# Dense-head attention scores rebuilt on full-height contractions with per-head masked queries, plus a semaphore for the attention residual and revised waits around the shared PSUM banks

A Trainium2 kernel in raw Bass, reviewed for correctness before it was run.

## The reference

~~~python
import numpy as np
import jax
import jax.numpy as jnp
def _softmax(x, axis=-1):
    return jax.nn.softmax(x, axis=axis)
def _gelu(x):
    return jax.nn.gelu(x, approximate=True)
def _silu(x):
    return jax.nn.silu(x)
def _sigmoid(x):
    return jax.nn.sigmoid(x)
def _layernorm(x, axis=-1, eps=1e-05):
    m = jnp.mean(x, axis=axis, keepdims=True)
    v = jnp.var(x, axis=axis, keepdims=True)
    return (x - m) / jnp.sqrt(v + eps)
def _scatter_add(tgt, idx, src, axis=0):
    return tgt.at[idx].add(src)
def _segment_sum(src, seg, n):
    return jax.ops.segment_sum(src, seg, n)
kernel_name = 'mk_macaron_d1_jaxref_r8_d56d55'
def setup_inputs(seed: int=0):
    np.random.seed(seed)
    _w = jnp.asarray
    def _L0_attn_setup():
        import jax, jax.numpy as jnp
        import numpy as np
        import math
        N_EMBD = 128
        N_HEAD = 16
        BLOCK_SIZE = 128
        B, T = (4, 128)
        key = jax.random.key(seed)
        ks = jax.random.split(key, 7)
        C = N_EMBD
        return {'x': jax.random.normal(ks[0], (B, T, C), dtype=jnp.float32), 'Wqk': jax.random.normal(ks[1], (C, 2 * C), dtype=jnp.float32) * 0.02, 'bqk': jnp.zeros((2 * C,), dtype=jnp.float32), 'Wgate': jax.random.normal(ks[2], (C, N_HEAD), dtype=jnp.float32) * 0.02, 'bgate': jnp.zeros((N_HEAD,), dtype=jnp.float32), 'Wproj': jax.random.normal(ks[3], (C, C), dtype=jnp.float32) * 0.02, 'bproj': jnp.zeros((C,), dtype=jnp.float32)}
    _L0_attn_in = _L0_attn_setup()
    def _L0_ffn_setup():
        import jax, jax.numpy as jnp
        import numpy as np
        B, T, D, E = (4, 128, 128, 8)
        HD = 4 * D
        key = jax.random.key(seed)
        k1, k2, k3, k4 = jax.random.split(key, 4)
        std = 0.5 * D ** (-0.5)
        bound = 3.0 ** 0.5 * std
        x = jax.random.normal(k1, (B, T, D), dtype=jnp.float32)
        router_w = jax.random.normal(k2, (E, D), dtype=jnp.float32) * 0.02
        expert_fc = jax.random.uniform(k3, (E, D, HD), dtype=jnp.float32, minval=-bound, maxval=bound)
        expert_proj = jax.random.normal(k4, (E, D, HD), dtype=jnp.float32) * 0.02
        return {'x': x, 'router_w': router_w, 'expert_fc': expert_fc, 'expert_proj': expert_proj}
    _L0_ffn_in = _L0_ffn_setup()
    _d = {'L0_attn_x': _L0_attn_in['x'], 'L0_attn_Wqk': _L0_attn_in['Wqk'], 'L0_attn_bqk': _L0_attn_in['bqk'], 'L0_attn_Wgate': _L0_attn_in['Wgate'], 'L0_attn_bgate': _L0_attn_in['bgate'], 'L0_attn_Wproj': _L0_attn_in['Wproj'], 'L0_attn_bproj': _L0_attn_in['bproj'], 'L0_ffn_router_w': _L0_ffn_in['router_w'], 'L0_ffn_expert_fc': _L0_ffn_in['expert_fc'], 'L0_ffn_expert_proj': _L0_ffn_in['expert_proj']}
    _x0 = _d['L0_attn_x']
    _d['L0_attn_x'] = jax.random.normal(jax.random.fold_in(jax.random.key(seed), 1), (8, 512, 128), dtype=_x0.dtype)
    del _x0
    return _d
def reference(L0_attn_x, L0_attn_Wqk, L0_attn_bqk, L0_attn_Wgate, L0_attn_bgate, L0_attn_Wproj, L0_attn_bproj, L0_ffn_router_w, L0_ffn_expert_fc, L0_ffn_expert_proj):
    def _L0_attn_ref(x, Wqk, bqk, Wgate, bgate, Wproj, bproj):
        import jax, jax.numpy as jnp
        import numpy as np
        import math
        N_EMBD = 128
        N_HEAD = 16
        BLOCK_SIZE = 128
        B, T = (4, 128)
        Bx, Tx, C = x.shape
        H = N_HEAD
        D = C // H
        windows = jnp.array([max(4, BLOCK_SIZE // 2 ** h) for h in range(H)], dtype=jnp.int32)
        qk = x @ Wqk + bqk
        q, k = jnp.split(qk, 2, axis=-1)
        v = k
        q = q.reshape(Bx, Tx, H, D).transpose(0, 2, 1, 3)
        k = k.reshape(Bx, Tx, H, D).transpose(0, 2, 1, 3)
        v = v.reshape(Bx, Tx, H, D).transpose(0, 2, 1, 3)
        i = jnp.arange(Tx)[:, None]
        j = jnp.arange(Tx)[None, :]
        mask = (j <= i)[None] & (j > i - windows[:, None, None])
        att = jnp.einsum('bhtd,bhsd->bhts', q, k) * (1.0 / math.sqrt(D))
        att = jnp.where(mask[None], att, -jnp.inf)
        att = jax.nn.softmax(att, axis=-1)
        out = jnp.einsum('bhts,bhsd->bhtd', att, v)
        combined = out.transpose(0, 2, 1, 3)
        gates = jax.nn.softmax(x @ Wgate + bgate, axis=-1)
        gated = (combined * gates[..., None]).reshape(Bx, Tx, C)
        return gated @ Wproj + bproj
    def _L0_ffn_ref(x, router_w, expert_fc, expert_proj):
        import jax, jax.numpy as jnp
        import numpy as np
        B, T, D, E = (4, 128, 128, 8)
        HD = 4 * D
        logits = jnp.einsum('btd,ed->bte', x, router_w)
        probs = jax.nn.softmax(logits, axis=-1)
        expert_ids = jnp.argmax(probs, axis=-1)
        mask = jax.nn.one_hot(expert_ids, E, dtype=x.dtype)
        h = jnp.einsum('btd,edh->ebth', x, expert_fc)
        h = jnp.square(jax.nn.relu(h))
        out_e = jnp.einsum('ebth,edh->ebtd', h, expert_proj)
        output = jnp.einsum('ebtd,bte->btd', out_e, mask)
        return output
    x = L0_attn_x
    x = x + 0.5 * _L0_ffn_ref(_layernorm(x, axis=-1), L0_ffn_router_w, L0_ffn_expert_fc, L0_ffn_expert_proj)
    x = x + _L0_attn_ref(_layernorm(x, axis=-1), L0_attn_Wqk, L0_attn_bqk, L0_attn_Wgate, L0_attn_bgate, L0_attn_Wproj, L0_attn_bproj)
    x = x + 0.5 * _L0_ffn_ref(_layernorm(x, axis=-1), L0_ffn_router_w, L0_ffn_expert_fc, L0_ffn_expert_proj)
    return x
_drawn_inputs = setup_inputs
def setup_inputs(seed=0):
    import zlib
    import numpy as np
    out = dict(_drawn_inputs(seed))
    spreads = {'L0_attn_bqk': (0.0, 0.8), 'L0_attn_bgate': (0.0, 0.8), 'L0_attn_bproj': (0.0, 0.1)}
    factors = {'L0_attn_Wqk': 8.0, 'L0_attn_Wgate': 8.0, 'L0_attn_Wproj': 8.0}
    for name, (base, spread) in spreads.items():
        noise = np.random.default_rng([zlib.crc32(name.encode()), seed]).standard_normal(out[name].shape)
        drawn = base * np.exp(spread * noise) if base else spread * noise
        out[name] = jnp.asarray(drawn.astype(out[name].dtype))
    for name, factor in factors.items():
        out[name] = (out[name] * factor).astype(out[name].dtype)
    return out
~~~

## The kernel before

This version failed with a data race:

~~~text
PsumBankConflict: PSUM bank conflict (core 0): PE WRITE(bank0) and the earlier PE WRITE(bank0) both use PSUM bank 0, partitions 0-31, and nothing orders them: the earlier instruction is PE instruction #540 and engine PE is only synchronized with PE instructions through #538. PSUM collision: two Tensor Engine matmuls from different row tiles (stationary operands at SBUF partitions 0 and 32, tiling mode 32x128) write the same PSUM bank quadrant (partitions 0-127 and 0-127) without ordering. The PE array runs different row tiles of one tiling mode concurrently; on trn2 this is NRT error 1004 (PSUM_COLLISION) at 4 or more fp32 columns per matmul and silently wrong sums at 1-2 columns. Order the two with a semaphore wait, or put them on different banks. (neuron-cc's scheduler fences such pairs, in a pass concourse does not run; Tile serializes the accesses to each PSUM bank.)
Prior Instruction I-3411 :  PE Matmult out=[dt.float32@bank0_set:[[512, 128], [1, 128]]] in=[dt.float32@kT_set:[[1024, 8], [1, 128]], dt.float32@qT_set:[[1024, 8], [1, 128]]] start_tensor_calc=False stop_tensor_calc=False tile_size=(32, 128) tile_position=(0, 0) 
Current Instruction I-3412 :  PE Matmult out=[dt.float32@bank0_set+128:[[512, 128], [1, 128]]] in=[dt.float32@kT_set+32768:[[1024, 8], [1, 128]], dt.float32@qT_set+32768:[[1024, 8], [1, 128]]] start_tensor_calc=False stop_tensor_calc=False tile_size=(32, 128) tile_position=(32, 0) 
~~~

Parts that the change does not touch are left out, as marked.

~~~python
import concourse.bass as bass
from concourse import mybir
from contextlib import ExitStack
B, T, C = 8, 512, 128
N_TILES = B * T // 128
N_HEADS, HEAD = 16, 8
WINDOWS = [max(4, 128 // 2 ** h) for h in range(N_HEADS)]
DENSE = 4
LIGHT = N_HEADS - DENSE
LC = LIGHT * HEAD
SHIFTS = 4
E, HID = 8, 512
KT = HID // 128
HALVES = 2
TH = N_TILES // HALVES
BH = B // HALVES
NBH = TH + E - 1
NB = HALVES * NBH
SCALE = HEAD ** -0.5
EPS = 1e-5
BIG = 1e30
QKG = 2 * C + N_HEADS
PAD = 8
PREV = [min(w, 128) for w in WINDOWS[:DENSE]]
SCORE_AT = []
for h in range(DENSE):
    SCORE_AT.append((h // 2, 0 if h % 2 == 0 else 128 + PREV[h - 1]))
BANK_COLS = [sum(128 + PREV[h] for h in (0, 1)), sum(128 + PREV[h] for h in (2, 3))]
CONST = {"ident": 128, "below": 128, "mask_first": DENSE * 128, "mask_rest": sum(BANK_COLS),
         "light_mask": 4 * LIGHT * 8, "first_of_ties": E, "block_no": NBH, "full_blocks": TH}
CONST_AT, _at = {}, 0
for _n, _w in CONST.items():
    CONST_AT[_n] = (_at, _at + _w)
    _at += _w
CONST_COLS = _at
def macaron(nc, x_in, w_qkg, b_qkg, w_q4, w_k4, b_q4, b_k4, w_proj, b_proj, w_router, w_fc, w_out, consts, out):
    f32, bf16, i32, u32 = mybir.dt.float32, mybir.dt.bfloat16, mybir.dt.int32, mybir.dt.uint32
    ALU, ACT, AX = mybir.AluOpType, mybir.ActivationFunctionType, mybir.AxisListType
    ds = bass.ds
    ctx = ExitStack()
    with ctx:
        def sb(name, shape, dt=f32):
            return ctx.enter_context(nc.sbuf_tensor(name, shape, dt))
        def sem(name):
            return ctx.enter_context(nc.semaphore(name))
        bank = [ctx.enter_context(nc.psum_tensor(f"bank{i}", [128, 512], f32)) for i in range(8)]
        x = sb("x", [128, N_TILES, C])
        xn = sb("xn", [128, N_TILES, C])
        yg = sb("yg", [128, N_TILES, C])
        sq = sb("sq", [128, TH, C])
        rowsum = sb("rowsum", [128, N_TILES])
        var = sb("var", [128, N_TILES])
        rstd = sb("rstd", [128, N_TILES])
        newton = sb("newton", [128, TH])
        fc = sb("fc", [128, E, HID])
        wo = sb("wo", [128, E, KT, C])
        wqkg = sb("wqkg", [128, QKG])
        bqkg = sb("bqkg", [128, QKG])
        wq4 = sb("wq4", [128, 128])
        wk4 = sb("wk4", [128, 128])
        bq4 = sb("bq4", [128, 1])
        bk4 = sb("bk4", [128, 1])
        wproj = sb("wproj", [128, C])
        bproj = sb("bproj", [128, C])
        wr = sb("wr", [128, E])
        cst = sb("cst", [128, CONST_COLS])
        ones = sb("ones", [128, 128])
        identb = sb("identb", [128, 128], bf16)
        maskb = sb("maskb", [128, DENSE * 128 + sum(BANK_COLS)], bf16)
        def const(name):
            a, b = CONST_AT[name]
            return cst[:, a:b]
        ident = const("ident")
        xnT = sb("xnT", [128, 2, 4 * 128])
        top = sb("top", [128, TH])
        top2 = sb("top2", [128, TH])
# ... lines 77 to 84 left out
        blk_end = sb("blk_end", [128, E])
        base = sb("base", [128, E])
        place = sb("place", [128, E, TH])
        slot_e = sb("slot_e", [128, TH, E])
        slot_f = sb("slot_f", [128, TH])
        slot = sb("slot", [128, N_TILES], i32)
        past = sb("past", [1, NBH, E])
        expert_f = sb("expert_f", [1, NBH])
        expert = sb("expert", [1, NB], i32)
        xs = sb("xs", [128, 2, C])
        xT = sb("xT", [128, 2, 128])
        r = sb("r", [128, 2, HID])
        hT = sb("hT", [128, 2, KT, 128])
        ys = sb("ys", [128, 2, C])
        xb = sb("xb", [128, 4, C])
        qT = sb("qT", [128, 2, 512])
        kT = sb("kT", [128, 2, 512])
        qkg = sb("qkg", [128, 2, 4, QKG])
        ks = sb("ks", [128, 2, 4, SHIFTS, LC])
        ks4 = sb("ks4", [128, 2, 4, SHIFTS, HEAD])
        prod = sb("prod", [128, 4, SHIFTS, LC])
        prod4 = sb("prod4", [128, 4, SHIFTS, HEAD])
        sc = sb("sc", [128, 4, LIGHT, 8])
        scm = sb("scm", [128, 4, LIGHT, 8])
        lmax = sb("lmax", [128, 4, LIGHT])
        pl = sb("pl", [128, 4, LIGHT, 8])
        osh = sb("osh", [128, 4, LC])
        o4 = sb("o4", [128, 4, HEAD])
        dmax = sb("dmax", [128, 4, DENSE])
        nmax = sb("nmax", [128, 4, DENSE])
        P = sb("P", [128, 2, DENSE, 256])
        PT = sb("PT", [128, 2, DENSE, 2, 128])
# ... lines 117 to 126 left out
        rows_d = nc.dram_tensor("rows_d", [NB * 128, C], f32, kind="Internal")
        y_d = nc.dram_tensor("y_d", [NB * 128, C], f32, kind="Internal")
        k_d = nc.dram_tensor("k_d", [PAD + B * T, LC], f32, kind="Internal")
# ... lines 130 to 172 left out
        ks_s = [sem(f"shifted_keys_loaded{u}") for u in range(2)]
        s_s = sem("dense_scores_ready")
        nmax_s = sem("dense_max_ready")
        p_s = sem("dense_probs_ready")
        pt_s = sem("dense_probs_transposed")
        ptc_s = sem("dense_probs_copied")
        pv_s = sem("dense_outputs_ready")
        lsc_s = sem("light_scores_ready")
        lp_s = sem("light_probs_ready")
        gl_s = sem("gate_logits_ready")
        ge_s = sem("gates_ready")
        gated_s = sem("gated_ready")
        gp_s = sem("gated_transposed")
        gT_s = sem("gated_copied")
        proj_s = sem("projection_ready")
        out_s = sem("output_stored")
        def span(h):
            return slice(h * TH, (h + 1) * TH)
        def shifted(j, u, k):
            q, v = j + (u + k) // 2, (u + k) % 2
            return q, v, q * 2 + v
        block = ctx.enter_context(nc.Block())
        @block.sync
        def _(sp):
            for h in range(HALVES):
                sp.dma_start(x[:, span(h), :], x_v[:, span(h), :]).then_inc(x_in_s[h], 16)
                if h == 0:
                    sp.dma_start(cst[:, :], consts).then_inc(const_s, 16)
                    sp.dma_start(wr[:, :], w_router).then_inc(route_w_s, 16)
            sp.wait_ge(cleared_s, 1)
            for h in range(HALVES):
                sp.dma_start(rows_d[h * NBH * 128:(h + 1) * NBH * 128, :].rearrange("(p n) c -> p n c", p=128),
                             yg[:, 0:NBH, :]).then_inc(zero_s, 16)
            sp.dma_start(k_d[0:PAD, :], yg[0:PAD, 0, 0:LC]).then_inc(zero_s, 16)
            sp.dma_start(fc[:, :, :], w_fc.rearrange("e d h -> d e h")).then_inc(ffn_w_s, 16)
# ... lines 208 to 213 left out
            def load(f, j, u):
                _, v, b = shifted(j, u, 0)
                sp.dma_start(xs[:, v, :], rows_d[ds(b * 128, 128), :]).then_inc(ld_s[v], 16)
            def store(f, j, u):
                _, v, b = shifted(j, u, 0)
                sp.wait_ge(y_s, b + (NB * f + 1))
                sp.dma_start(y_d[ds(b * 128, 128), :], ys[:, v, :]).then_inc(st_s[v], 16)
            def ffn(f):
                def step(j, u, load_ahead=True, store_back=True, scattered=0):
# ... lines 223 to 252 left out
            def keys(i, q, u):
                sp.wait_ge(qkg_s, i * 4 + 4)
                sp.dma_start(k_d[ds(i * T + PAD, T), :].rearrange("(t p) c -> p t c", p=128),
                             qkg[:, u, :, C + DENSE * HEAD:2 * C]).then_inc(kw_s, 16)
                sp.wait_ge(kw_s, i * 16 + 16)
                for s in range(SHIFTS):
# ... lines 259 to 275 left out
        def _(pool):
            pool.memset(yg[:, 0:NBH, :], 0.0).then_inc(cleared_s, 1)
            pool.memset(ones[:, :], 1.0).then_inc(cleared_s, 1)
            pool.memset(P[:, :, :, :], 0.0).then_inc(cleared_s, 1)
            pool.memset(sc[:, :, :, :], 0.0).then_inc(cleared_s, 1)
            def scatter(f, h):
                pool.wait_ge(slot_s, HALVES * f + h + 1)
                for t in range(h * TH, (h + 1) * TH):
                    pool.indirect_dma_start(
                        out=rows_d[:, :], out_offset=bass.IndirectOffsetOnAxis(ap=slot[:, t:t + 1].bitcast(u32), axis=0),
                        in_=xn[:, t, :], in_offset=None).then_inc(scat_s[h], 16)
            def gather(f, h):
                for u in range(2):
# ... lines 289 to 295 left out
            def squares(h):
# ... lines 297 to 299 left out
                pool.tensor_tensor(x[:, span(h), :], x[:, span(h), :],
                                   bproj[:, :].unsqueeze(1).to_broadcast([128, TH, C]), ALU.add).then_inc(bias_s, 1)
            pool.wait_ge(zero_s, 48)
            scatter(0, 0)
# ... lines 304 to 313 left out
        def _(act):
# ... lines 315 to 324 left out
            def route(f, h):
                for g in range(BH):
# ... lines 327 to 330 left out
                    act.activation(xnT[:, n % 2, :], bank[6][:, :], ACT.Copy).then_inc(rt_xT_s, 1)
            def ffn_step(f, j, u, first=True, mid=True, last=True):
                _, _, b = shifted(j, u, 0)
                n = b + NB * f
# ... lines 335 to 347 left out
                if last:
# ... lines 349 to 352 left out
                    act.activation(ys[:, v, :], bank[4][:, 0:128], ACT.Copy).then_inc(y_s, 1)
            def ffn(f, mid_at=None, mid_work=None):
                act.wait_ge(px_s, NB * f + 1)
                act.activation(xT[:, 0, :], bank[5][:, 0:128], ACT.Copy).then_inc(xT_s, 1)
# ... lines 357 to 365 left out
                    mid_work()
                    lo = mid_at
                with act.Fori(lo, NB // 2 - 1) as j:
                    ffn_step(f, j, 0)
                    ffn_step(f, j, 1)
                ffn_step(f, NB // 2 - 1, 0)
                ffn_step(f, NB // 2 - 1, 1, first=False)
                ffn_step(f, NB // 2, 0, first=False)
                ffn_step(f, NB // 2, 1, first=False, mid=False)
            def project(i, u, first):
                act.wait_ge(a_px_s, i + 1)
                if not first:
                    act.wait_ge(qkg_p_s, i * 4 - 4)
                act.activation(xnT[:, u, :], bank[5][:, :], ACT.Copy).then_inc(a_xT_s, 1)
                act.wait_ge(qk_s, i * 2 + 1)
                act.activation(qT[:, u, :], bank[6][:, :], ACT.Identity, bias=bq4[:, 0:1]).then_inc(qkT_s, 1)
                act.wait_ge(qk_s, i * 2 + 2)
                act.activation(kT[:, u, :], bank[7][:, :], ACT.Identity, bias=bk4[:, 0:1]).then_inc(qkT_s, 1)
            def dense_probs(i, t):
                act.wait_ge(nmax_s, i * 4 + (t + 1))
                for h in range(DENSE):
                    if t == 0:
                        s, p = bank[0][:, h * 128:(h + 1) * 128], P[:, 0, h, 128:256]
                    else:
                        k, a0 = SCORE_AT[h]
                        w = 128 + PREV[h]
                        s, p = bank[k][:, a0:a0 + w], P[:, t % 2, h, 256 - w:256]
                    act.activation(p, s, ACT.Exp, bias=nmax[:, t, h:h + 1], scale=SCALE,
                                   accum_out=den[:, t, h:h + 1]).then_inc(p_s, 1)
            def copy_probs(i, t):
                for k in range(1 if t == 0 else 2):
                    act.wait_ge(pt_s, i * 7 + ((1 if t == 0 else 2 * t) + k))
                    if t == 0:
                        dst = PT[:, 0, :, 1, :]
                        src = bank[2][:, :].rearrange("p (h q) -> p h q", h=DENSE)
                    else:
                        dst = PT[:, t % 2, 2 * k:2 * k + 2, :, :].rearrange("p h a q -> p (h a q)")
                        src = bank[2 + k][:, :]
                    act.activation(dst, src, ACT.Copy).then_inc(ptc_s, 1)
            def attend(i, u, ahead):
                act.wait_ge(gl_s, i + 1)
# ... lines 407 to 410 left out
                act.wait_ge(lsc_s, i + 1)
                act.activation(pl[:, :, :, :], scm[:, :, :, :], ACT.Exp, scale=SCALE).then_inc(lp_s, 1)
                copy_probs(i, 1)
                dense_probs(i, 2)
# ... lines 415 to 436 left out
        def _(dve):
            steps = [0]
            def step(ins):
                steps[0] += 1
                ins.then_inc(step_s, 1)
                dve.wait_ge(step_s, steps[0])
            def centre(n, h):
                step(nc.vector.tensor_reduce(rowsum[:, span(h)], x[:, span(h), :], AX.X, ALU.add))
                nc.vector.scalar_tensor_tensor(
                    xn[:, span(h), :], rowsum[:, span(h)].unsqueeze(2).to_broadcast([128, TH, C]), -1.0 / C,
                    x[:, span(h), :], ALU.mult, ALU.add).then_inc(cent_s, 1)
            def spread(n, h):
                dve.wait_ge(sq_s, n + 1)
                nc.vector.tensor_reduce(var[:, span(h)], sq[:, :, :], AX.X, ALU.add).then_inc(var_s, 1)
                dve.wait_ge(var_s, n + 1)
                step(nc.vector.tensor_scalar(var[:, span(h)], var[:, span(h)], 1.0 / C, EPS, ALU.mult, ALU.add))
                step(nc.vector.tensor_scalar(rstd[:, span(h)].bitcast(i32), var[:, span(h)].bitcast(i32),
# ... lines 454 to 464 left out
            def route(f, h):
# ... lines 466 to 469 left out
                def along(ap):
                    return ap.unsqueeze(2).to_broadcast([128, TH, E])
                dve.wait_ge(logit_s, BH * (n + 1))
                step(nc.vector.tensor_reduce(top[:, :], logits, AX.X, ALU.max))
                step(nc.vector.tensor_tensor(tied[:, :, :], logits, along(top[:, :]), ALU.is_equal))
# ... lines 475 to 477 left out
                nc.vector.tensor_tensor(hot[:, :, :], tied[:, :, :], along(top2[:, :]),
                                        ALU.is_equal).then_inc(hot_s, 1)
                dve.wait_ge(rank_s, n + 1)
                step(nc.vector.tensor_copy(cnt[:, :, :], counts))
                flat = lambda a: a[:, :, :].rearrange("p e t -> p (e t)")
# ... lines 483 to 501 left out
                nc.vector.tensor_scalar(slot[:, span(h)], slot_f[:, :], float(h * NBH * 128), None,
                                        ALU.add).then_inc(slot_s, 1)
            def relu(f, j, u, settled=True):
                _, v, b = shifted(j, u, 0)
                n = b + NB * f
                dve.wait_ge(h_s, n + 1)
                if settled:
                    dve.wait_ge(rT_s, n - 1)
                nc.vector.tensor_scalar(r[:, v, :], bank[v][:, :], 0.0, None, ALU.max).then_inc(r_s, 1)
            def half_residual(f, h):
                dve.wait_ge(gath_s[h], 16 * TH * (f + 1))
                nc.vector.scalar_tensor_tensor(x[:, span(h), :], yg[:, span(h), :], 0.5, x[:, span(h), :],
                                               ALU.mult, ALU.add).then_inc(xres_s, 1)
                dve.wait_ge(xres_s, HALVES * f + h + 1)
            def ffn(f, mid_at=None, mid_work=None):
                relu(f, 0, 0, False)
                relu(f, 0, 1, False)
# ... lines 519 to 528 left out
            def normalise_batch(i, first):
                if not first:
                    dve.wait_ge(a_px_s, i)
                nc.vector.tensor_tensor(xb[:, :, :], xn[:, ds(i * 4, 4), :],
                                        rstd[:, ds(i * 4, 4)].unsqueeze(2).to_broadcast([128, 4, C]),
                                        ALU.mult).then_inc(xb_s, 1)
            def add_bias(i, u, t):
                dve.wait_ge(qkg_p_s, i * 4 + (t + 1))
                nc.vector.tensor_tensor(qkg[:, u, t, :], bank[5 + t % 3][:, 0:QKG], bqkg[:, :],
                                        ALU.add).then_inc(qkg_s, 1)
            def dense_max(i, t):
                dve.wait_ge(s_s, i * 4 + (t + 1))
                if t == 0:
                    step(nc.vector.tensor_reduce(dmax[:, t, :], bank[0][:, :].rearrange("p (h k) -> p h k", h=DENSE),
                                                 AX.X, ALU.max))
                else:
                    for h in range(DENSE):
                        k, a0 = SCORE_AT[h]
                        step(nc.vector.tensor_reduce(dmax[:, t, h:h + 1], bank[k][:, a0:a0 + 128 + PREV[h]],
                                                     AX.X, ALU.max))
                nc.vector.tensor_scalar(nmax[:, t, :], dmax[:, t, :], -SCALE, None, ALU.mult).then_inc(nmax_s, 1)
            def over_d(a):
                return a.unsqueeze(a.ndim).to_broadcast(list(a.shape) + [HEAD])
            def light_scores(i, q, u):
                lq = qkg[:, u, :, DENSE * HEAD:C]
                dve.wait_ge(ks_s[u], q * (32 * SHIFTS) + 32 * SHIFTS)
                nc.vector.tensor_tensor(prod[:, :, :, :], ks[:, u, :, :, :],
                                        lq.unsqueeze(2).to_broadcast([128, 4, SHIFTS, LC]), ALU.mult).then_inc(step_s, 1)
                step(nc.vector.tensor_tensor(prod4[:, :, :, :], ks4[:, u, :, :, :],
                                             lq[:, :, 0:HEAD].unsqueeze(2).to_broadcast([128, 4, SHIFTS, HEAD]), ALU.mult))
                steps[0] += 1
                dve.wait_ge(step_s, steps[0])
                for t in range(4):
                    nc.vector.tensor_reduce(
                        sc[:, t, :, SHIFTS:].rearrange("p h s -> p s h"),
                        prod[:, t, :, :].rearrange("p s (h d) -> p s h d", d=HEAD), AX.X, ALU.add).then_inc(step_s, 1)
                steps[0] += 4
                step(nc.vector.tensor_reduce(sc[:, :, 0, 0:SHIFTS], prod4[:, :, :, :], AX.X, ALU.add))
# ... lines 567 to 573 left out
            def gate_logits(i, u):
                g = qkg[:, u, :, 2 * C:]
                dve.wait_ge(qkg_s, i * 4 + 4)
                step(nc.vector.tensor_reduce(gmax[:, :], g, AX.X, ALU.max))
                nc.vector.tensor_tensor(gl[:, :, :], g, gmax[:, :].unsqueeze(2).to_broadcast([128, 4, N_HEADS]),
                                        ALU.subtract).then_inc(gl_s, 1)
            def light_outputs(i, u):
                dve.wait_ge(lp_s, i + 1)
                nc.vector.tensor_reduce(den[:, :, DENSE:], pl[:, :, :, :], AX.X, ALU.add).then_inc(step_s, 1)
                steps[0] += 1
                for s in range(SHIFTS):
# ... lines 585 to 589 left out
                nc.vector.tensor_reduce(osh[:, :, :], prod[:, :, :, :].rearrange("p t s c -> p t c s"), AX.X,
                                        ALU.add).then_inc(step_s, 1)
                steps[0] += 1
                step(nc.vector.tensor_reduce(o4[:, :, :], prod4[:, :, :, :].rearrange("p t s d -> p t d s"), AX.X, ALU.add))
                step(nc.vector.tensor_tensor(osh[:, :, 0:HEAD], osh[:, :, 0:HEAD], o4[:, :, :], ALU.add))
            def gate(i, u):
                dve.wait_ge(ge_s, i + 1)
                step(nc.vector.tensor_reduce(gsum[:, :], ge[:, :, :], AX.X, ALU.add))
                dve.wait_ge(p_s, i * 16 + 16)
                step(nc.vector.tensor_tensor(dg[:, :, :], den[:, :, :], gsum[:, :].unsqueeze(2).to_broadcast([128, 4, N_HEADS]),
                                             ALU.mult))
                step(nc.vector.reciprocal(rc[:, :, :], dg[:, :, :]))
                step(nc.vector.tensor_tensor(fac[:, :, :], ge[:, :, :], rc[:, :, :], ALU.mult))
                step(nc.vector.tensor_tensor(gated[:, :, DENSE * HEAD:].rearrange("p t (h d) -> p t h d", d=HEAD),
                                             osh[:, :, :].rearrange("p t (h d) -> p t h d", d=HEAD),
                                             over_d(fac[:, :, DENSE:]), ALU.mult))
                dve.wait_ge(pv_s, i * 4 + 4)
                nc.vector.tensor_tensor(gated[:, :, 0:DENSE * HEAD].rearrange("p t (h d) -> p t h d", d=HEAD),
                                        bank[4][:, 0:4 * DENSE * HEAD].rearrange("p (t h d) -> p t h d", t=4, d=HEAD),
                                        over_d(fac[:, :, 0:DENSE]), ALU.mult).then_inc(gated_s, 1)
            def attended(i, h):
                dve.wait_ge(proj_s, i + 1)
                dve.wait_ge(bias_s, h + 1)
                step(nc.vector.tensor_tensor(x[:, ds(i * 4, 4), :], bank[7][:, :].rearrange("p (t c) -> p t c", t=4),
                                             x[:, ds(i * 4, 4), :], ALU.add))
            def attend(i, q, u, ahead, h):
                gate_logits(i, u)
                dense_max(i, 0)
                dense_max(i, 1)
                light_scores(i, q, u)
                if ahead:
                    normalise_batch(i + 1, False)
                dense_max(i, 2)
                light_outputs(i, u)
                dense_max(i, 3)
                if ahead:
                    for t in range(4):
                        add_bias(i + 1, 1 - u, t)
                gate(i, u)
                attended(i, h)
            dve.wait_ge(const_s, 16)
            dve.wait_ge(cleared_s, 4)
            for h in range(HALVES):
                dve.wait_ge(x_in_s[h], 16)
                centre(h, h)
                spread(h, h)
                normalise(h)
                if h == 0:
                    pass
                route(0, h)
            ffn(0)
            dve.wait_ge(att_w_s, 16 * 8)
            for h in range(HALVES):
                half_residual(0, h)
                centre(2 + h, h)
                spread(2 + h, h)
            normalise_batch(0, True)
            for t in range(4):
                add_bias(0, 0, t)
            for i in range(B):
                attend(i, i // 2, i % 2, i + 1 < B, i // BH)
                if i == BH - 1:
                    centre(4, 0)
                    spread(4, 0)
                    normalise(0)
                if i == BH + 1:
                    route(1, 0)
            centre(5, 1)
            def second_route():
                spread(5, 1)
                normalise(1)
                route(1, 1)
            ffn(1, 4, second_route)
            for h in range(HALVES):
                half_residual(1, h)
        @block.tensor
        def _(pe):
            def route(f, h):
                n = HALVES * f + h
                pe.wait_ge(norm_s, n + 1)
                for g in range(BH):
                    m = n * BH + g
                    if m:
                        pe.wait_ge(rt_xT_s, m)
                    for t in range(4):
                        mm = pe.transpose(bank[6][:, t * 128:(t + 1) * 128], xn[:, h * TH + g * 4 + t, :], ident)
                    mm.then_inc(rt_px_s, 1)
                    pe.wait_ge(rt_xT_s, m + 1)
                    for t in range(4):
                        a = (g * 4 + t) * E
                        mm = pe.matmul(bank[7][:, a:a + E], xnT[:, m % 2, t * 128:(t + 1) * 128], wr[:, :],
                                       start=True, stop=True)
                    mm.then_inc(logit_s, 1)
            def rank(f, h):
                n = HALVES * f + h
# ... lines 685 to 688 left out
            def ffn_step(f, j, u, ahead=True, mid=True, r_back=1, y_back=1):
# ... lines 690 to 698 left out
                if mid:
                    pe.wait_ge(xT_s, n + 1)
                    if r_back == 1 and y_back != 3:
                        pe.wait_ge(r_s, n - 1)
                    pe.matmul(bank[v][:, :], xT[:, v, :], fc[:, ds(e, 1), :], start=True, stop=True).then_inc(h_s, 1)
                    experts[v] = e
                if r_back:
# ... lines 706 to 709 left out
                    for k in range(KT):
                        mm = pe.transpose(bank[2 + w][:, k * 128:(k + 1) * 128], r[:, w, k * 128:(k + 1) * 128], ident)
                    mm.then_inc(rT_s, 1)
                if y_back in (1, 2):
                    _, w, b2 = shifted(j, u, -2)
# ... lines 715 to 718 left out
                    for k in range(KT):
                        mm = pe.matmul(bank[4][:, 0:128], hT[:, w, k, :], wo[:, ds(e2, 1), k, :],
                                       start=(k == 0), stop=(k == KT - 1))
                    mm.then_inc(py_s, 1)
            experts = [None, None]
            def ffn(f, mid_at=None, mid_work=None):
                pe.wait_ge(ffn_w_s, 32)
                pe.wait_ge(ld_s[0], (NB // 2 * f + 1) * 16)
# ... lines 727 to 737 left out
                    lo = mid_at
                with pe.Fori(lo, NB // 2 - 1) as j:
                    ffn_step(f, j, 0)
                    ffn_step(f, j, 1)
                ffn_step(f, NB // 2 - 1, 0)
                ffn_step(f, NB // 2 - 1, 1, ahead=False)
                ffn_step(f, NB // 2, 0, ahead=False, mid=False)
                ffn_step(f, NB // 2, 1, ahead=False, mid=False, r_back=0)
            def transpose_batch(i):
                pe.wait_ge(xb_s, i + 1)
                for t in range(4):
                    mm = pe.transpose(bank[5][:, t * 128:(t + 1) * 128], xb[:, t, :], ident)
                mm.then_inc(a_px_s, 1)
            def project_dense(i, u):
                pe.wait_ge(a_xT_s, i + 1)
                for k, w in enumerate((wq4, wk4)):
                    pe.matmul(bank[6 + k][:, :], w[:, :], xnT[:, u, :], start=True, stop=True).then_inc(qk_s, 1)
            def project_tile(i, u, t):
                if t == 1:
                    pe.wait_ge(qkT_s, i * 2 + 1)
                if t == 2:
                    pe.wait_ge(qkT_s, i * 2 + 2)
                if t == 3:
                    pe.wait_ge(qkg_s, i * 4 + 1)
                pe.matmul(bank[5 + t % 3][:, 0:QKG], xnT[:, u, t * 128:(t + 1) * 128], wqkg[:, :],
                          start=True, stop=True).then_inc(qkg_p_s, 1)
            def scores(i, u, t, first):
                if t == 0:
                    pe.wait_ge(qkT_s, i * 2 + 2)
                if not (first and t == 0):
                    pe.wait_ge(p_s, i * 16 + t * 4)
                if t == 0:
                    pe.matmul(bank[0][:, :], identb[:, :], maskb[:, 0:DENSE * 128], start=True, stop=False)
                else:
                    a = DENSE * 128
                    for k in range(2):
                        pe.matmul(bank[k][:, 0:BANK_COLS[k]], identb[:, :], maskb[:, a:a + BANK_COLS[k]],
                                  start=True, stop=False)
                        a += BANK_COLS[k]
                for h in range(DENSE):
                    rows = slice(32 * h, 32 * h + HEAD)
                    if t == 0:
                        k, a0, w = 0, h * 128, 128
                        last = h == DENSE - 1
                    else:
                        (k, a0), w = SCORE_AT[h], 128 + PREV[h]
                        last = h % 2 == 1
                    mm = pe.matmul(bank[k][:, a0:a0 + w], qT[rows, u, t * 128:(t + 1) * 128],
                                   kT[rows, u, (t + 1) * 128 - w:(t + 1) * 128], start=False, stop=last)
                mm.then_inc(s_s, 1)
            def turn_probs(i, t, first):
                for k in range(1 if t == 0 else 2):
                    pe.wait_ge(p_s, i * 16 + (t * 4 + (4 if t == 0 else 2 * k + 2)))
                    if t:
                        pe.wait_ge(ptc_s, i * 7 + (2 * t - 1 + k - (0 if (t == 1 and k) else 0)) if not (t == 1 and k == 1)
                                   else i * 7 + 1)
                    for c in range(4):
                        if t == 0:
                            src = P[:, 0, c, 128:256]
                        else:
                            src = P[:, t % 2, 2 * k + c // 2, 128 * (c % 2):128 * (c % 2) + 128]
                        mm = pe.transpose(bank[2 + k][:, c * 128:(c + 1) * 128], src, ident)
                    mm.then_inc(pt_s, 1)
            def outputs(i, u, t):
                v0 = C
                pe.wait_ge(ptc_s, i * 7 + (2 * t + 1))
                for h in range(DENSE):
                    o = bank[4][:, t * DENSE * HEAD + h * HEAD:t * DENSE * HEAD + (h + 1) * HEAD]
                    v = slice(v0 + h * HEAD, v0 + (h + 1) * HEAD)
                    mm = pe.matmul(o, PT[:, t % 2, h, 1, :], qkg[:, u, t, v], start=True, stop=(t == 0))
                    if t:
                        mm = pe.matmul(o, PT[:, t % 2, h, 0, :], qkg[:, u, t - 1, v], start=False, stop=True)
                mm.then_inc(pv_s, 1)
            def finish(i):
                pe.wait_ge(gated_s, i + 1)
                for t in range(4):
                    mm = pe.transpose(bank[6][:, t * 128:(t + 1) * 128], gated[:, t, :], ident)
                mm.then_inc(gp_s, 1)
                pe.wait_ge(gT_s, i + 1)
                for t in range(4):
                    mm = pe.matmul(bank[7][:, t * 128:(t + 1) * 128], gT[:, t * 128:(t + 1) * 128], wproj[:, :],
                                   start=True, stop=True)
                mm.then_inc(proj_s, 1)
            def attend(i, u, ahead, first):
                pe.wait_ge(qkg_s, i * 4 + 4)
# ... lines 823 to 844 left out
            pe.wait_ge(const_s, 16)
            pe.wait_ge(cleared_s, 4)
            pe.wait_ge(route_w_s, 16)
            for h in range(HALVES):
                route(0, h)
                rank(0, h)
            ffn(0)
            pe.wait_ge(y_s, NB)
            pe.wait_ge(att_w_s, 16 * 8)
            pe.wait_ge(masks_s, 2)
            transpose_batch(0)
            project_dense(0, 0)
            for t in range(4):
                project_tile(0, 0, t)
            for i in range(B):
                if i:
                    pass
                attend(i, i % 2, i + 1 < B, i == 0)
                if i == BH + 1:
                    route(1, 0)
                    rank(1, 0)
            ffn(1, 4, lambda: (route(1, 1), rank(1, 1)))
def kernel(**inputs):
    import numpy as np
    import concourse.bacc as bacc
    from concourse import mybir as mb
    from concourse.bass_utils import run_bass_kernel_spmd as run
    a = {k.split("_", 1)[1]: np.ascontiguousarray(v) for k, v in inputs.items()}
    wqk, bqk = a["attn_Wqk"], a["attn_bqk"]
    def spread_heads(w):
        z = np.zeros((w.shape[0], 32 - HEAD), w.dtype)
        return np.concatenate([p for h in range(DENSE) for p in (w[:, h * HEAD:(h + 1) * HEAD], z)], axis=1)
    p = np.arange(128)
    key = np.arange(-128, 128)
    lag = p[:, None] - key[None, :]
    off = [np.where((lag >= 0) & (lag < w), 0.0, -BIG) for w in WINDOWS[:DENSE]]
    o = np.arange(7, -1, -1)
    light = np.zeros((128, 4, LIGHT, 8))
    light[:, :, 1:, :SHIFTS] = -BIG
    light[:, 0, :, :] = np.minimum(light[:, 0, :, :], np.where(p[:, None, None] < o[None, None, :], -BIG, 0.0))
    consts = {
        "ident": np.eye(128), "below": np.triu(np.ones((128, 128)), 1),
        "mask_first": np.concatenate([m[:, 128:] for m in off], axis=1),
        "mask_rest": np.concatenate([m[:, 128 - v:] for m, v in zip(off, PREV)], axis=1),
        "light_mask": light.reshape(128, -1),
        "first_of_ties": np.tile(np.arange(E, 0, -1), (128, 1)),
        "block_no": np.tile(np.arange(NBH), (128, 1)),
        "full_blocks": np.tile(128 * np.arange(TH), (128, 1)),
    }
    consts = np.concatenate([consts[n] for n in CONST], axis=1).astype(np.float32)
    arrays = {
        "x": a["attn_x"],
        "w_qkg": np.concatenate([wqk, a["attn_Wgate"]], axis=1),
        "b_qkg": np.concatenate([bqk, a["attn_bgate"]])[None, :],
        "w_q4": spread_heads(wqk[:, :C]), "w_k4": spread_heads(wqk[:, C:]),
        "b_q4": spread_heads(bqk[None, :C]).reshape(128, 1), "b_k4": spread_heads(bqk[None, C:]).reshape(128, 1),
        "w_proj": a["attn_Wproj"], "b_proj": a["attn_bproj"][None, :],
        "w_router": a["ffn_router_w"].T, "w_fc": a["ffn_expert_fc"],
        "w_out": a["ffn_expert_proj"].transpose(0, 2, 1), "consts": consts,
    }
    arrays = {k: np.ascontiguousarray(v) for k, v in arrays.items()}
    nc = bacc.Bacc("TRN2", target_bir_lowering=False, num_devices=1)
    args = [nc.dram_tensor(f"in_{n}", v.shape, mb.dt.from_np(v.dtype), kind="ExternalInput").ap() for n, v in arrays.items()]
    out = nc.dram_tensor("out_rows", (B, T, C), mb.dt.float32, kind="ExternalOutput").ap()
    macaron(nc, *args, out)
    r = run(nc, [{f"in_{n}": v for n, v in arrays.items()}], core_ids=[0])
    return r.results[0]["out_rows"]
~~~

## The change

The four dense heads used to contract over 8 rows at partitions 0, 32, 64 and 96, which put different PE row tiles into one PSUM bank. ScalarE now writes four copies of the transposed queries, each masked by a 0/1 column of `head_rows` and given only its own head's bias, so every score matmul contracts over all 128 partitions against the shared `kT`. A new semaphore `att_s` reports that VectorE has read the projection out of bank 7, so PE can reuse that bank safely. The wait in `turn_probs` is restated so that at t=2 and t=3 it names exactly the copy that last read the bank.

~~~diff
--- before.py
+++ after.py
@@ -26,9 +26,9 @@
 for h in range(DENSE):
     SCORE_AT.append((h // 2, 0 if h % 2 == 0 else 128 + PREV[h - 1]))
 BANK_COLS = [sum(128 + PREV[h] for h in (0, 1)), sum(128 + PREV[h] for h in (2, 3))]
 CONST = {"ident": 128, "below": 128, "mask_first": DENSE * 128, "mask_rest": sum(BANK_COLS),
-         "light_mask": 4 * LIGHT * 8, "first_of_ties": E, "block_no": NBH, "full_blocks": TH}
+         "light_mask": 4 * LIGHT * 8, "first_of_ties": E, "block_no": NBH, "full_blocks": TH, "head_rows": DENSE}
 CONST_AT, _at = {}, 0
 for _n, _w in CONST.items():
     CONST_AT[_n] = (_at, _at + _w)
     _at += _w
@@ -57,9 +57,9 @@
         wqkg = sb("wqkg", [128, QKG])
         bqkg = sb("bqkg", [128, QKG])
         wq4 = sb("wq4", [128, 128])
         wk4 = sb("wk4", [128, 128])
-        bq4 = sb("bq4", [128, 1])
+        bq4 = sb("bq4", [128, DENSE])
         bk4 = sb("bk4", [128, 1])
         wproj = sb("wproj", [128, C])
         bproj = sb("bproj", [128, C])
         wr = sb("wr", [128, E])
@@ -96,9 +96,9 @@
         r = sb("r", [128, 2, HID])
         hT = sb("hT", [128, 2, KT, 128])
         ys = sb("ys", [128, 2, C])
         xb = sb("xb", [128, 4, C])
-        qT = sb("qT", [128, 2, 512])
+        qT = sb("qT", [128, 2, DENSE, 512])
         kT = sb("kT", [128, 2, 512])
         qkg = sb("qkg", [128, 2, 4, QKG])
         ks = sb("ks", [128, 2, 4, SHIFTS, LC])
         ks4 = sb("ks4", [128, 2, 4, SHIFTS, HEAD])
@@ -184,8 +184,9 @@
         gated_s = sem("gated_ready")
         gp_s = sem("gated_transposed")
         gT_s = sem("gated_copied")
         proj_s = sem("projection_ready")
+        att_s = sem("attention_added")
         out_s = sem("output_stored")
         def span(h):
             return slice(h * TH, (h + 1) * TH)
         def shifted(j, u, k):
@@ -377,9 +378,11 @@
                 if not first:
                     act.wait_ge(qkg_p_s, i * 4 - 4)
                 act.activation(xnT[:, u, :], bank[5][:, :], ACT.Copy).then_inc(a_xT_s, 1)
                 act.wait_ge(qk_s, i * 2 + 1)
-                act.activation(qT[:, u, :], bank[6][:, :], ACT.Identity, bias=bq4[:, 0:1]).then_inc(qkT_s, 1)
+                for h in range(DENSE):
+                    act.activation(qT[:, u, h, :], bank[6][:, :], ACT.Identity, bias=bq4[:, h:h + 1],
+                                   scale=const("head_rows")[:, h:h + 1]).then_inc(qkT_s, 1)
                 act.wait_ge(qk_s, i * 2 + 2)
                 act.activation(kT[:, u, :], bank[7][:, :], ACT.Identity, bias=bk4[:, 0:1]).then_inc(qkT_s, 1)
             def dense_probs(i, t):
                 act.wait_ge(nmax_s, i * 4 + (t + 1))
@@ -609,10 +612,10 @@
                                         over_d(fac[:, :, 0:DENSE]), ALU.mult).then_inc(gated_s, 1)
             def attended(i, h):
                 dve.wait_ge(proj_s, i + 1)
                 dve.wait_ge(bias_s, h + 1)
-                step(nc.vector.tensor_tensor(x[:, ds(i * 4, 4), :], bank[7][:, :].rearrange("p (t c) -> p t c", t=4),
-                                             x[:, ds(i * 4, 4), :], ALU.add))
+                nc.vector.tensor_tensor(x[:, ds(i * 4, 4), :], bank[7][:, :].rearrange("p (t c) -> p t c", t=4),
+                                        x[:, ds(i * 4, 4), :], ALU.add).then_inc(att_s, 1)
             def attend(i, q, u, ahead, h):
                 gate_logits(i, u)
                 dense_max(i, 0)
                 dense_max(i, 1)
@@ -648,13 +651,15 @@
                 add_bias(0, 0, t)
             for i in range(B):
                 attend(i, i // 2, i % 2, i + 1 < B, i // BH)
                 if i == BH - 1:
+                    dve.wait_ge(att_s, BH)
                     centre(4, 0)
                     spread(4, 0)
                     normalise(0)
                 if i == BH + 1:
                     route(1, 0)
+            dve.wait_ge(att_s, B)
             centre(5, 1)
             def second_route():
                 spread(5, 1)
                 normalise(1)
@@ -749,22 +754,24 @@
                     mm = pe.transpose(bank[5][:, t * 128:(t + 1) * 128], xb[:, t, :], ident)
                 mm.then_inc(a_px_s, 1)
             def project_dense(i, u):
                 pe.wait_ge(a_xT_s, i + 1)
+                if i >= 2:
+                    pe.wait_ge(att_s, i - 1)
                 for k, w in enumerate((wq4, wk4)):
                     pe.matmul(bank[6 + k][:, :], w[:, :], xnT[:, u, :], start=True, stop=True).then_inc(qk_s, 1)
             def project_tile(i, u, t):
                 if t == 1:
-                    pe.wait_ge(qkT_s, i * 2 + 1)
+                    pe.wait_ge(qkT_s, i * (DENSE + 1) + DENSE)
                 if t == 2:
-                    pe.wait_ge(qkT_s, i * 2 + 2)
+                    pe.wait_ge(qkT_s, i * (DENSE + 1) + DENSE + 1)
                 if t == 3:
                     pe.wait_ge(qkg_s, i * 4 + 1)
                 pe.matmul(bank[5 + t % 3][:, 0:QKG], xnT[:, u, t * 128:(t + 1) * 128], wqkg[:, :],
                           start=True, stop=True).then_inc(qkg_p_s, 1)
             def scores(i, u, t, first):
                 if t == 0:
-                    pe.wait_ge(qkT_s, i * 2 + 2)
+                    pe.wait_ge(qkT_s, i * (DENSE + 1) + DENSE + 1)
                 if not (first and t == 0):
                     pe.wait_ge(p_s, i * 16 + t * 4)
                 if t == 0:
                     pe.matmul(bank[0][:, :], identb[:, :], maskb[:, 0:DENSE * 128], start=True, stop=False)
@@ -774,24 +781,22 @@
                         pe.matmul(bank[k][:, 0:BANK_COLS[k]], identb[:, :], maskb[:, a:a + BANK_COLS[k]],
                                   start=True, stop=False)
                         a += BANK_COLS[k]
                 for h in range(DENSE):
-                    rows = slice(32 * h, 32 * h + HEAD)
                     if t == 0:
                         k, a0, w = 0, h * 128, 128
                         last = h == DENSE - 1
                     else:
                         (k, a0), w = SCORE_AT[h], 128 + PREV[h]
                         last = h % 2 == 1
-                    mm = pe.matmul(bank[k][:, a0:a0 + w], qT[rows, u, t * 128:(t + 1) * 128],
-                                   kT[rows, u, (t + 1) * 128 - w:(t + 1) * 128], start=False, stop=last)
+                    mm = pe.matmul(bank[k][:, a0:a0 + w], qT[:, u, h, t * 128:(t + 1) * 128],
+                                   kT[:, u, (t + 1) * 128 - w:(t + 1) * 128], start=False, stop=last)
                 mm.then_inc(s_s, 1)
             def turn_probs(i, t, first):
                 for k in range(1 if t == 0 else 2):
                     pe.wait_ge(p_s, i * 16 + (t * 4 + (4 if t == 0 else 2 * k + 2)))
                     if t:
-                        pe.wait_ge(ptc_s, i * 7 + (2 * t - 1 + k - (0 if (t == 1 and k) else 0)) if not (t == 1 and k == 1)
-                                   else i * 7 + 1)
+                        pe.wait_ge(ptc_s, i * 7 + (1 if t == 1 else 2 * t - 2 + k))
                     for c in range(4):
                         if t == 0:
                             src = P[:, 0, c, 128:256]
                         else:
@@ -856,14 +861,14 @@
             project_dense(0, 0)
             for t in range(4):
                 project_tile(0, 0, t)
             for i in range(B):
-                if i:
-                    pass
                 attend(i, i % 2, i + 1 < B, i == 0)
                 if i == BH + 1:
+                    pe.wait_ge(att_s, i + 1)
                     route(1, 0)
                     rank(1, 0)
+            pe.wait_ge(att_s, B)
             ffn(1, 4, lambda: (route(1, 1), rank(1, 1)))
 def kernel(**inputs):
     import numpy as np
     import concourse.bacc as bacc
@@ -889,16 +894,21 @@
         "light_mask": light.reshape(128, -1),
         "first_of_ties": np.tile(np.arange(E, 0, -1), (128, 1)),
         "block_no": np.tile(np.arange(NBH), (128, 1)),
         "full_blocks": np.tile(128 * np.arange(TH), (128, 1)),
+        "head_rows": p[:, None] // 32 == np.arange(DENSE)[None, :],
     }
     consts = np.concatenate([consts[n] for n in CONST], axis=1).astype(np.float32)
+    no_bias = np.zeros(HEAD, bqk.dtype)
+    b_q4 = np.concatenate([spread_heads(np.concatenate([bqk[h * HEAD:(h + 1) * HEAD] if g == h else no_bias
+                                                        for g in range(DENSE)])[None, :]).reshape(128, 1)
+                           for h in range(DENSE)], axis=1)
     arrays = {
         "x": a["attn_x"],
         "w_qkg": np.concatenate([wqk, a["attn_Wgate"]], axis=1),
         "b_qkg": np.concatenate([bqk, a["attn_bgate"]])[None, :],
         "w_q4": spread_heads(wqk[:, :C]), "w_k4": spread_heads(wqk[:, C:]),
-        "b_q4": spread_heads(bqk[None, :C]).reshape(128, 1), "b_k4": spread_heads(bqk[None, C:]).reshape(128, 1),
+        "b_q4": b_q4, "b_k4": spread_heads(bqk[None, C:]).reshape(128, 1),
         "w_proj": a["attn_Wproj"], "b_proj": a["attn_bproj"][None, :],
         "w_router": a["ffn_router_w"].T, "w_fc": a["ffn_expert_fc"],
         "w_out": a["ffn_expert_proj"].transpose(0, 2, 1), "consts": consts,
     }
~~~

## The check

The check is the build for the chip, then a run in the instruction-level simulator with its race detector on. The run must end, and the outputs must be finite and agree with the reference within bounds. The ways it can end:

A. it passes
B. a data race: two accesses to the same memory (SBUF, PSUM or DRAM) that nothing orders, a PSUM bank conflict among them
C. a semaphore race: a wait that different increments can meet, or an increment or clear that is not ordered with a wait and can change what the wait sees
D. deadlock or hang: instructions wait on each other for ever, whether the build finds the cycle, the simulator stops, or the run times out
E. NaN or inf turns up in an output or on the way
F. wrong values: finite, but they differ from the reference by more than the check allows
G. a read of memory that was never written or still holds another tile's data, or an access out of bounds
H. the build refuses the kernel: no space, an operand or instruction that the hardware rules do not allow, or a check of the builder such as low-precision accumulation
I. the chip stops the program with an error

## The review, before the run

**Score matmuls.** Both operands are now `qT[:, u, h, ...]` and `kT[:, u, ...]`, 128 rows each. The mask matmul before them uses `identb`, also 128 rows, so every write to banks 0 and 1 comes from the same row tile and the reported conflict is gone. Values hold. `kT` is zero outside rows 32h..32h+7, `head_rows` is `p // 32 == h`, and column h of `b_q4` carries only head h's bias, so the other heads add exact zeros. `start=True` on the mask covers every column read later (512, 448 and 304).

**`qkT_s`.** There are now five increments per batch, four for q and one for k, all from ScalarE in order.
- `project_tile` t=1 overwrites bank 6 after `i * 5 + 4`.
- `project_tile` t=2 overwrites bank 7 after `i * 5 + 5`.
- `scores` waits for `i * 5 + 5`.

All three match. Overwriting `qT[:, u]` two batches later is covered by the `qk_s` wait, which comes after `scores(i-2)` on PE.

**Bank 7 and `att_s`.** `attended(k)` is the (k+1)th increment. `project_dense(i)` needs `attended(i-2)`, which is count i-1, and that is what it waits for. Batch 1 needs none: its previous reader is `add_bias(0, 2)`, covered by `qkg_s` at the top of `attend`. `route(1, 0)` waits for 6 after batch 5, and `ffn(1)` waits for 8. VectorE's own waits (4 before `centre(4, 0)`, 8 before `centre(5, 1)`) replace the removed `step`, and the Python step counter drops together with its increment. No cycle appears, because the latest PE work that `attended(i-2)` depends on is `finish(i-2)`, earlier in PE order.

**Banks 2 and 3.** Copies count 1, then 2,3, 4,5 and 6,7 per batch.
- t=1 waits for 1. Bank 2's last reader is copy 1, and bank 3's is the previous batch.
- t=2 waits for 2 and 3; t=3 waits for 4 and 5. Each is the last reader of that bank.
- t=0 of the next batch is covered by `outputs(i, 3)`, which waits for 7.

**Other banks.**
- 0 and 1: `p_s` at `i*16 + t*4` follows both the VectorE max and the ScalarE exponentials.
- 4: read after `pv_s` 4, rewritten after `gated_s`.
- 5: `a_xT_s`, then `qkg_s`.
- 6: `qkT_s`, `gated_s`, `gT_s`.

**SBUF reuse.**
- `P`: zeroed once; a slot is rewritten after the `pt_s` wait two tiles earlier.
- `qkg`, `ks`, `xb`, `gated` and `gT` are each ordered by a semaphore that follows the last reader.
- `den`: ScalarE columns 0-3 and VectorE columns 4-15 are interleaved but disjoint.
- `PT`: `outputs(i, t)` must precede `turn_probs(i, t+2)` on PE. That order is in lines not shown.

**Loads.** ScalarE now reads the `head_rows` columns of `cst`. It reaches that point through `a_px_s`, and PE waited for `const_s` and `att_w_s` first. `bq4` and `b_q4` are both [128, 4].

**Build.** The Trainium skill's page "ScalarE: Activation LUTs" allows [128,1] pointers for both scale and bias. `qT` grows from 4 to 16 KiB per partition. Summing the visible tensors and estimating the hidden ones gives about 203 KiB, against roughly 208 KiB usable in the skill's "SBUF — State Buffer" page. It fits, with little margin. The boolean `head_rows` is promoted in `np.concatenate` and cast to float32. `CONST_COLS` follows the dictionary.

**Numerics.** Masked scores stay near -1e30 and finite, the exponent gives 0, and the diagonal keeps every denominator positive. A near-tie in the second router could flip an expert, but fp32 makes that unlikely.

**Least trusted place.** The old version stopped at the first pair of score matmuls. Everything after them (the hidden PE and ScalarE `attend` order, light heads, `ffn(1)` with its mid-loop route) has never run. An unordered pair there is the main risk. Every handover that can be seen closes.

Chances: A 0.63, B 0.15, C 0.02, D 0.06, E 0.01, F 0.06, G 0.02, H 0.04, I 0.01.

Forecast: A

## The result

The version passed the check.

## Why

**Banks 0 and 1, the place that failed before.** The earlier run stopped on score matmuls at SBUF partitions 0 and 32, in two row tiles, writing bank 0 without ordering. Now `qT[:, u, h, t * 128:(t + 1) * 128]` and `kT[:, u, ...]` both span 128 partitions, as does the mask matmul through `identb`. All writes of an accumulation group share one row tile. These two results, failure before and pass after, decide that part.

**Head separation.** An activation computes `func(scale * in + bias)`, so a 0/1 scale masks the input but not the bias. Both are masked: `const("head_rows")[:, h:h + 1]` as scale and `bq4[:, h:h + 1]` as bias, with other heads' biases set to zero. Passing the old single column to all four copies would have added other heads' query biases times their keys to each score. The `bqk` input is nonzero, so the values would be wrong (not run).

**`qkT_s`.** Each batch gives 4 + 1 increments. The waits became `i * (DENSE + 1) + DENSE` and `i * (DENSE + 1) + DENSE + 1`, while `qk_s` keeps two per batch and `i * 2 + 1`, `i * 2 + 2`. Left at `i * 2 + 1`, `project_tile` in batch 0 would pass after the first of four reads of bank 6 and overwrite it under the other three (not run).

**Bank 7.** Three of its handovers need a closer look.
- `project_dense(i)` for i ≥ 2 waits for `att_s` at i - 1, the count that `attended(i - 2)` brings.
- After batch 5, PE waits for 6 before `route(1, 0)`. VectorE then reads those logits, so for i = 7 the `att_s` count of 6 is already old. The order comes from `xb_s`: `normalise_batch(7)` follows `route(1, 0)` on VectorE, and `transpose_batch(7)`, then `a_px_s` and `a_xT_s`, lead to `project_dense(7)`.
- `finish(7)` has no `project_dense(8)` before it. Its wait `gated_s` ≥ 8 is met by a VectorE instruction that follows `attended(6)` in that engine's in-order queue.

**The residual in `x`.** `attended` no longer waits on `step_s`. Instead `dve.wait_ge(att_s, BH)` precedes `centre(4, 0)`, and `dve.wait_ge(att_s, B)` precedes `centre(5, 1)`. Dropping `step` also drops its Python count, so later `step_s` waits stay right. Keeping the count without the increment would have hung VectorE (not run).

**Banks 2 and 3.** Copies per batch are 1 (t=0), 2 and 3, 4 and 5, 6 and 7. `1 if t == 1 else 2 * t - 2 + k` asks t=2 for 2 and 3, and t=3 for 4 and 5: the last read of the same bank. The old expression asked for 3 and 4, then 5 and 6, each one copy later than the last read of the same bank. One lower than the new values would no longer reach the bank's last copy, and the order would rest on other waits: at t=2 the `p_s` wait would still give it, because `copy_probs(i, 1)` precedes `dense_probs(i, 2)` on ScalarE (not run).

**Not settled.** No run leaves out one edit, so the pass does not show that the `att_s` wait in `project_dense` or the new `turn_probs` count was needed. Nor does it show how much margin the output bounds or SBUF had.

## On a chip

The pass does not show the chip's activation and matmul rounding, on which a near-tie in either router depends; nothing shown measures this. The Trainium skill's page "PSUM — Partial Sum Buffer" says a collision on the chip ends with status 1004 and wrong data, so the orderings above matter there too, and the code orders `finish(7)` after `attended(6)` through VectorE's in-order queue and `gated_s`.

## The review in hindsight

The forecast was right. What decided it was matching each edited wait to the reader it must follow: five `qkT_s` increments per batch against the three changed waits, copies 1 to 7 against the `turn_probs` waits, and `attended(i-2)` against `att_s` at i-1.

The bank 7 paragraph has a real gap. "`project_dense(i)` needs `attended(i-2)`" names the last reader for most batches, but for i = 7 the last reader is VectorE in `route(1, 0)`, placed after batch 5. `att_s` does not cover that read; the `xb_s` chain does. The paragraph also skips `finish(7)`, which overwrites what `attended(6)` read with no `att_s` wait between them, because `ahead` is false in the last batch. Both could be closed from the printed code, so the sentence "Every handover that can be seen closes" claimed more than had been worked out.

Naming the part that had never run as least trusted was fair, since the earlier run stopped at the first score tile.

## What to carry to other kernels

When one producer instruction becomes several that each increment its semaphore, rescale every wait on that semaphore, and check whether the semaphores on the other side of the handshake still count as before. When matmuls with short contractions share a PSUM bank, check the start partitions of their stationary operands: different row tiles of one tiling mode that write the same PSUM bank quadrant need ordering or different banks, and contracting over all 128 rows with zeroed rows avoids the clash. If zeroing is done through an activation's scale, mask the bias as well, because it is added after the scale. For a shared bank, find the last reader trip by trip, including the trips where another phase is interleaved and the last one, where look-ahead stops.
